# A change to a kernel

A Trainium2 kernel in raw Bass. Each change is traced through the code before it is run; then its result is given, and at the end why.

## The inputs

From the reference program:

~~~python
kernel_name = 'mk_gnn_ffn_d1_gnn_r8_297c6f'
~~~

The reference program's inputs, by name, type and shape:

~~~text
x: float32 [12500, 256]
src: int32 [200000]
dst: int32 [200000]
edge_weight: float32 [200000]
L0_gnn_weight: float32 [256, 256]
L0_gnn_b: float32 [256]
L0_ffn_gamma: float32 [256]
L0_ffn_beta: float32 [256]
L0_ffn_Wr: float32 [256, 8]
L0_ffn_br: float32 [8]
L0_ffn_W1: float32 [8, 256, 512]
L0_ffn_b1: float32 [8, 512]
L0_ffn_W2: float32 [8, 512, 256]
L0_ffn_b2: float32 [8, 256]
~~~

## The kernel

This version passes the check below. Parts that the changes do not touch are left out, as marked.

~~~python
from contextlib import ExitStack
import concourse.bass as bass
from concourse import mybir
F32 = mybir.dt.float32
I32 = mybir.dt.int32
U32 = mybir.dt.uint32
BF16 = mybir.dt.bfloat16
F16 = mybir.dt.float16
ALU = mybir.AluOpType
ACT = mybir.ActivationFunctionType
AX_X = mybir.AxisListType.X
P = 128
NODES, D = 12500, 256
EDGES = 200000
EXPERTS, HID = 8, 512
EPS = 1e-5
NT = -(-NODES // P)
TAIL = NODES - (NT - 1) * P
KD, KH = D // P, HID // P
# ... lines 20 to 24 left out
BINS = NT + 1
# ... lines 26 to 29 left out
SLOTT = STEPS * PER
NSLOT = SLOTT * P
FAR = 1 << 20
BEYOND = float(1 << 25)
EROWS = 2 * P
NE = (2 * NODES + EXPERTS * (EROWS - 1)) // EROWS
NE += NE % 2
FILLS = 16
ECAP = (-(-NODES // EROWS) + 1) * EROWS
ZERO_AT = EXPERTS * ECAP
LANES = 7
# ... lines 41 to 46 stand in the diff
    return i * len(steps) + steps.index(name) + 1
def rounds(eng, n, body):
    body(0)
    with eng.Fori(1, n - 1) as i:
        body(i)
    body(n - 1)
def is_first(i):
    return isinstance(i, int) and i == 0
def is_last(i, n):
    return isinstance(i, int) and i == n - 1
# ... lines 57 to 59 left out
POS = ("int", "row", "col", "addr", "rec")
RT_DVE = ("stats", "aggr", "rstd", "scaled", "xn")
# ... lines 62 to 77 stand in the diff
        def sem(name):
            return ctx.enter_context(nc.semaphore(name))
        def sem2(name):
            return [sem(f"{name}{i}") for i in range(2)]
        acc = sb("acc", [P, NT, D])
        flat = acc[:, :, :].rearrange("p t d -> p (t d)")
        wsize = EXPERTS * KD * HID // 2
        w1h, w1l = (flat[:, k * wsize:(k + 1) * wsize].bitcast(F16)
                    .rearrange("p (e k n) -> p e k n", e=EXPERTS, k=KD) for k in range(2))
        w2h, w2l = (flat[:, k * wsize:(k + 1) * wsize].bitcast(F16)
# ... lines 88 to 96 stand in the diff
        src_sb, dst_sb = (flat[:, k * COLS:(k + 1) * COLS].bitcast(I32) for k in range(2))
        ew_sb = flat[:, 2 * COLS:3 * COLS]
        ramp_i = flat[:, 3 * COLS:3 * COLS + SLOTT].bitcast(I32)
        late = recs_f.rearrange("p t w -> p (t w)")
        y_rt = late[:, 0:2 * LANES * D].rearrange("p (b s n) -> p b s n", b=2, s=LANES)
        xnT_rt = late[:, 2 * LANES * D:3 * LANES * D].rearrange("p (s n) -> p s n", s=LANES)
        stats_at = 3 * LANES * D
        mv_x1 = late[:, stats_at:stats_at + 2 * NT].rearrange("p (t w) -> p t w", w=2)
        std_x1, rstd_x1, shift_x1 = (late[:, stats_at + k * NT:stats_at + (k + 1) * NT] for k in range(2, 5))
        ended = late[0:1, stats_at:stats_at + NE * EXPERTS].rearrange("p (j e) -> p j e", e=EXPERTS)
        ex_xT = late[:, 0:4 * EROWS].bitcast(F16).rearrange("p (s n) -> p s n", s=2)
        ex_hh, ex_hl = (late[:, 4 * EROWS * (1 + k):4 * EROWS * (2 + k)].bitcast(F16)
                        .rearrange("p (s n) -> p s n", s=2) for k in range(2))
        fill = sb("fill", [P, SLOTT // FILLS, 4], I32)
# ... lines 111 to 117 stand in the diff
        onesf = sb("onesf", [P, P])
        ident = sb("ident", [P, P])
        ident16 = sb("ident16", [P, P], F16)
# ... lines 121 to 128 left out
        work = sb("work", [P, 4 * KD * HID])
        one_hots = BINS * PER // 2
        hot = work[:, 0:2 * one_hots].bitcast(BF16).rearrange("p (s b c) -> p s b c", s=2, b=BINS)
# ... lines 132 to 143 stand in the diff
        bintile_i = sb("bintile_i", [P, BINS], I32)
        bintile = sb("bintile", [P, BINS])
# ... lines 146 to 169 left out
        em8 = sb("em8", [P, EXPERTS])
        b1_rows = sb("b1_rows", [EXPERTS * KH, P])
        b1T = sb("b1T", [P, EXPERTS * KH])
        logits = sb("logits", [P, LANES, EXPERTS])
# ... lines 174 to 192 stand in the diff
        etile = sb("etile", [P, EXPERTS])
        eend = sb("eend", [P, EXPERTS])
# ... lines 195 to 202 stand in the diff
        def counts(b):
            return bank[b][:, 0:NG].rearrange("p (b c) -> p b c", c=GRP)
        def hot_of(sub, gidx):
            return hot[:, sub, :, GRP * gidx:GRP * gidx + GRP]
        s_src, s_edge, s_par = sem("s_src"), sem("s_edge"), sem("s_par")
# ... lines 208 to 213 stand in the diff
        s_mid, s_base, s_based, s_colT, s_ends, s_tbl = (sem(n) for n in (
            "s_mid", "s_base", "s_based", "s_colT", "s_ends", "s_tbl"))
        s_rank, s_read, s_count, s_red, s_pos = (sem(n) for n in (
            "s_rank", "s_read", "s_count", "s_red", "s_pos"))
        s_scat = sem2("s_scat")
        s_xin, s_ln_dve, s_ln_act, s_ln_pe, s_hst = (sem2(n) for n in (
            "s_xin", "s_ln_dve", "s_ln_act", "s_ln_pe", "s_hst"))
        s_recin = sem2("s_recin")
        s_row = [sem(f"s_row{k}") for k in range(PER)]
        s_pick, s_sum, s_acc = sem("s_pick"), sem("s_sum"), sem("s_acc")
        s_rt_dve, s_rt_act, s_rtT_pe, s_rtT_act, s_lg_pe, s_x1st = (sem(n) for n in (
# ... lines 225 to 240 stand in the diff
            eng.sem_inc(s_held[which], 1)
        def loads(eng, ap, top):
            return nc.values_load_multi_w_load_instructions(
                ap, engines=(eng.engine,), min_val=0, max_val=top, skip_runtime_bounds_check_because="a table of the program's own")[1]
# ... lines 245 to 250 left out
        def _(sp):
# ... lines 252 to 264 left out
            sp.wait_ge(s_zero, 2)
            part = SLOTT // FILLS
            grid = edges_sorted.rearrange("(p t) w -> p t w", p=P)
# ... lines 268 to 274 stand in the diff
                    n = TAIL if is_last(i, NP_) and sub else P
                    if not is_first(i):
                        sp.wait_ge(s_ln_dve[sub], done(LN_DVE, "norm", i - 1))
                    sp.dma_start(xin[0:n, sub, :], x_rows[bass.ds(t * P, n), :]).then_inc(s_xin[sub], 16)
                for sub in range(2):
                    t = 2 * i + sub
                    sp.wait_ge(s_ln_act[sub], done(LN_ACT, "h", i))
                    sp.dma_start(h_rows[bass.ds(t * P, P), :], h_out[:, sub, :]).then_inc(s_hst[sub], 16)
# ... lines 283 to 285 left out
            def sorted_step(i):
                for sub in range(2):
                    step = 2 * i + sub
                    if not is_first(i):
                        sp.wait_ge(s_sum, PER * (step - 1))
# ... lines 291 to 315 stand in the diff
            def expert_step(i):
# ... lines 317 to 346 stand in the diff
            g.iota(ramp_i, [[1, SLOTT]], base=0, channel_multiplier=0).then_inc(s_const, 1)
            g.iota(numbers[:, :, :], [[1, BINS], [0, PER]], base=0, channel_multiplier=0,
                   allow_small_or_imprecise_dtypes=True).then_inc(s_numbers, 1)
# ... lines 350 to 354 left out
            g.affine_select(out=tri[:, :], in_=tri[:, :], compare_op=ALU.is_gt, fill=0.0, base=0,
                            pattern=[[1, P]], channel_multiplier=-1).then_inc(s_const, 1)
            g.affine_select(out=rest[:, :], in_=rest[:, :], compare_op=ALU.is_ge, fill=0.0, base=0,
                            pattern=[[-1, P]], channel_multiplier=1).then_inc(s_const, 1)
            g.affine_select(out=ident[:, :], in_=ident[:, :], compare_op=ALU.not_equal, fill=1.0, base=0,
# ... lines 360 to 366 stand in the diff
                    held(pool, "pool", s_pos, done(POS, "rec", 2 * i + sub))
                    for k in range(PER):
                        pool.indirect_dma_start(
                            out=edges_sorted[:, :],
                            out_offset=bass.IndirectOffsetOnAxis(ap=addr[:, sub, k:k + 1], axis=0),
                            in_=rec_out[:, sub, k, :], in_offset=None,
                            bounds_check=NSLOT - 1, oob_is_err=False).then_inc(s_scat[sub], 16)
            rounds(pool, NP_, scatter_step)
            pool.wait_ge(s_cleared, 2)
            for sub in range(2):
                pool.wait_ge(s_hst[sub], 16 * NP_)
            def gather_step(i):
                for sub in range(2):
                    step = 2 * i + sub
                    held(pool, "pool", s_recin[sub], 16 * (i + 1))
                    for k in range(PER):
                        if k % 4 == 0 and not (is_first(i) and sub == 0):
                            held(pool, "pool", s_sum, PER * step - PER + k + 4)
                        pool.indirect_dma_start(
                            out=rows[:, k, :], out_offset=None, in_=h_rows[:, :],
                            in_offset=bass.IndirectOffsetOnAxis(ap=rec_in[:, sub, k, 0:1], axis=0),
                            bounds_check=NODES - 1, oob_is_err=False).then_inc(s_row[k], 16)
            rounds(pool, STEPS // 2, gather_step)
            def dispatch_turns(i):
# ... lines 391 to 419 stand in the diff
            pe.wait_ge(s_made, 7)
            pe.wait_ge(s_const, 9)
            def hist_step(i):
                for sub in range(2):
                    pe.wait_ge(s_hot, 2 * i + sub + 1)
                    for gidx in range(GRPS):
                        last = mm(counts(gidx % 2), ones[:, :], hot_of(sub, gidx),
                                  start=is_first(i) and sub == 0 and gidx < 2,
                                  stop=is_last(i, NP_) and sub == 1 and gidx >= GRPS - 2, skip_group_check=True)
                    last.then_inc(s_hist, 1)
            rounds(pe, NP_, hist_step)
            pe.wait_ge(s_ends, 1)
            mm(bank[2][0:NT, 0:1], binend[0:1, 0:NT], onesf[0:1, 0:1], start=True, stop=True).then_inc(s_colT, 1)
# ... lines 433 to 436 left out
            pe.wait_ge(s_past, 1)
# ... lines 438 to 442 left out
            def rank(t, sub, gidx):
                if gidx == 0:
                    pe.wait_ge(s_hot, t + (NT + 1))
# ... lines 446 to 451 left out
            def ln_T(i, sub):
                pe.wait_ge(s_ln_dve[sub], done(LN_DVE, "norm", i))
                for k in range(KD):
                    last = nc.tensor.transpose(bank[2 + sub][:, k * P:(k + 1) * P],
                                               normed[:, sub, k * P:(k + 1) * P], ident[:, :])
                last.then_inc(s_ln_pe[sub], 1)
            def ln_h(i, sub):
                pe.wait_ge(s_ln_act[sub], done(LN_ACT, "nT", i))
                for k in range(KD):
                    last = mm(bank[4 + sub][:, 0:D], normedT[:, sub, k * P:(k + 1) * P], gw_sb[:, k, :],
# ... lines 462 to 532 left out
            def turn_rows(i):
                for sub in range(2):
                    bT = bank[4 * sub][:, :].bitcast(F16).rearrange("p (q h n) -> p q h n", q=4, h=2)
                    pe.wait_ge(s_exin[sub], 16 * (i + 1))
                    for h in range(2):
                        for q in range(4):
                            last = nc.tensor.transpose(bT[:, q, h, :], ex_x[:, sub, h, q * P:(q + 1) * P],
# ... lines 540 to 542 left out
            def expert_step(i):
                exp = loads(pe, tile_expert[0:1, bass.ds(2 * i, 2)], EXPERTS - 1)
                for sub in range(2):
                    xT = ex_xT[:, sub, :].rearrange("p (w k n) -> p w k n", w=2, k=KD)
                    pe.wait_ge(s_exT_act[sub], i + 1)
                    for c in range(KH):
                        for k in range(KD):
                            w = [t[:, bass.ds(exp[sub], 1), k, c * P:(c + 1) * P].rearrange("p a n -> p (a n)")
                                 for t in (w1h, w1l)]
                            last = pairs_mm(bank[4 * sub + 1 + c // 2][:, c % 2 * EROWS:(c % 2 + 1) * EROWS],
# ... lines 553 to 557 left out
                for sub in range(2):
                    pe.wait_ge(s_ex_dve[sub], done(EX_DVE, "low_b", i))
                    for h in range(2):
                        for c in range(KH):
# ... lines 562 to 564 left out
                            last = pairs_mm(bank[4 * sub + 3][:, h * D:(h + 1) * D],
# ... lines 566 to 570 left out
        def _(act):
# ... lines 572 to 615 left out
            def y_of(turn, b):
                for k in range(LANES):
                    at = LANES * turn + k
# ... lines 619 to 624 stand in the diff
                    turn = 2 * i + b
                    act.wait_ge(s_rt_dve, done(RT_DVE, "aggr", turn))
                    a.activation(std_rt[:, :], mv_rt[:, :, 1], ACT.Sqrt, bias=eps[:, 0:1]).then_inc(s_rt_act, 1)
                    if not (is_last(i, TURNS // 2) and b):
# ... lines 629 to 634 stand in the diff
                    a.copy(pairs[:, b, :, 0:D], y_rt[:, b]).then_inc(s_rt_act, 1)
                    for k in range(0, LANES, 2):
                        n = min(2, LANES - k)
                        act.wait_ge(s_rtT_pe, lane_banks * turn + k // 2 + 1)
                        a.copy(xnT_rt[:, k:k + n, :],
# ... lines 640 to 655 stand in the diff
            def take_xT(i):
                for sub in range(2):
                    act.wait_ge(s_exT_pe[sub], i + 1)
                    a.copy(ex_xT[:, sub, :], bank[4 * sub][:, :].bitcast(F16)).then_inc(s_exT_act[sub], 1)
            take_xT(0)
            def expert_step(i):
                exp = loads(act, tile_expert[0:1, bass.ds(2 * i, 2)], EXPERTS - 1)
                for sub in range(2):
                    for half in range(2):
                        held(act, "act", s_ex_pe[sub], done(EX_PE, ("up_a", "up_b")[half], i))
                        for c in range(2 * half, 2 * half + 2):
                            last = a.activation(ex_h[:, sub, c * EROWS:(c + 1) * EROWS],
# ... lines 668 to 670 left out
                        last.then_inc(s_ex_act[sub], 1)
# ... lines 672 to 675 left out
        def _(dve):
            v = nc.vector
            link_count = [0]
            def link(ins, s=s_mid):
                link_count[0] += 1
                ins.then_inc(s, 1)
                dve.wait_ge(s, link_count[0])
            v.memset(src_sb[:, :], NT * P).then_inc(s_made, 1)
# ... lines 684 to 688 left out
            v.memset(xin[:, :, :], 0.0).then_inc(s_made, 1)
            v.memset(chosen[:, :, :], 0.0)
# ... lines 691 to 696 stand in the diff
            link(v.tensor_scalar(ramp_i[:, 0:COLS], src_sb[:, :], 7, None, ALU.arith_shift_right))
            v.tensor_copy(bins16[:, :], ramp_i[:, 0:COLS]).then_inc(s_recs, 1)
# ... lines 699 to 705 left out
            link(v.tensor_scalar(em8[:, :], ramp[:, 0:EXPERTS], float(EXPERTS), None, ALU.subtract))
            dve.wait_ge(s_const, 9)
# ... lines 708 to 714 stand in the diff
            def hist_step(i):
                for sub in range(2):
                    if not is_first(i):
# ... lines 718 to 720 left out
            dve.wait_ge(s_hist, NT)
# ... lines 722 to 738 left out
            v.tensor_scalar(past[0:NT, :], ramp[0:NT, :], endcol[0:NT, 0:1], None, ALU.is_ge).then_inc(s_past, 1)
            quarter = SLOTT // 4
            for q in range(4):
                dve.wait_ge(s_tbl, 4)
                v.tensor_scalar(tile_bin[0:1, q * quarter:(q + 1) * quarter], bank[3 + q][0:1, 0:quarter],
                                float(NT - 1), None, ALU.min).then_inc(s_tbl, 1)
# ... lines 745 to 823 left out
            def stats_turn(i):
                for k in range(LANES):
                    last = v.bn_stats(stats_rt[:, k, :], acc[:, bass.ds(LANES * i + k, 1), :]
                                      .rearrange("p a d -> p (a d)"))
                last.then_inc(s_stats, 1)
                held(dve, "dve", s_stats, 3 * i + 1)
                for k in range(LANES):
                    last = v.bn_aggr(mv_rt[:, k, :], stats_rt[:, k, :])
                last.then_inc(s_stats, 1)
                dve.wait_ge(s_stats, 3 * i + 2)
                v.tensor_copy(mv_x1[:, bass.ds(LANES * i, LANES), :], mv_rt[:, :, :]).then_inc(s_stats, 1)
            rounds(dve, TURNS, stats_turn)
            dve.wait_ge(s_stats, 3 * TURNS)
# ... lines 837 to 840 left out
            v.scalar_tensor_tensor(out=shift_x1[:, :], in0=mv_x1[:, :, 0], scalar=-1.0, in1=rstd_x1[:, :],
                                   op0=ALU.mult, op1=ALU.mult).then_inc(s_scale, 1)
            def over_experts(ap):
                return ap.unsqueeze(2).broadcast_to([P, LANES, EXPERTS])
            def over_lanes(ap):
                return ap.unsqueeze(1).broadcast_to([P, LANES, EXPERTS])
            def low_parts(turn, b):
                dve.wait_ge(s_rt_act, done(RT_ACT, "high", turn))
                v.tensor_tensor(pairs[:, b, :, D:HL], y_rt[:, b], pairs[:, b, :, 0:D], ALU.subtract).then_inc(s_low, 1)
            def top_two(turn, last_turn):
                def top(name, ins):
                    ins.then_inc(s_top, 1)
                    dve.wait_ge(s_top, done(TOP, name, turn))
                def largest(c, values):
                    n = c + 1
# ... lines 856 to 863 stand in the diff
                    logits[:, :, :], bank[4][:, 0:LANES * EXPERTS].rearrange("p (t e) -> p t e", e=EXPERTS),
                    over_lanes(br_sb[:, :]), ALU.add))
                largest(0, logits[:, :, :])
                top("masked", v.scalar_tensor_tensor(out=masked[:, :, :], in0=hots[:, 0], scalar=-HUGE,
                                                     in1=logits[:, :, :], op0=ALU.mult, op1=ALU.add))
                largest(1, masked[:, :, :])
                if last_turn:
                    v.tensor_scalar(hots[:, :, LANES - 1, :], hots[:, :, LANES - 1, :], valid[:, 0:1], None,
# ... lines 872 to 880 stand in the diff
                    dve.wait_ge(s_place, done(PLACE, name, turn))
                dve.wait_ge(s_prefix, turn + 1)
                counted = bank[5][:, 0:(LANES + 1) * EXPERTS].rearrange("p (t e) -> p t e", e=EXPERTS)
                place("slot", v.tensor_tensor(slot[:, :, :], counted[:, 0:LANES, :], over_lanes(taken[:, :]), ALU.add))
                v.tensor_tensor(taken[:, :], taken[:, :], counted[:, LANES, :], ALU.add).then_inc(s_place, 1)
                place("own", v.tensor_tensor(own[:, :, :, :], hots[:, :, :, :],
                                             slot[:, :, :].unsqueeze(1).broadcast_to([P, 2, LANES, EXPERTS]), ALU.mult))
                place("sum", v.tensor_reduce(own_slot[:, :, :], own[:, :, :, :], AX_X, ALU.add))
# ... lines 889 to 895 stand in the diff
                    v.scalar_tensor_tensor(out=low[:, e].rearrange("p k n -> p (k n)"), in0=w_in[:, e % 2, n, :],
                                           scalar=WSCALE, in1=high[:, e].rearrange("p k n -> p (k n)"),
                                           op0=ALU.mult, op1=ALU.subtract).then_inc(s_wlow, 1)
            def router_turns(i):
                for b in range(2):
                    turn = 2 * i + b
                    first_turn = is_first(i) and b == 0
                    def lanes(one):
                        for k in range(LANES):
                            last = one(k)
                        last.then_inc(s_rt_dve, 1)
                    def stats_of(k):
                        dve.wait_ge(s_y, LANES * turn + k + 1)
# ... lines 909 to 915 left out
                    dve.wait_ge(s_rt_act, done(RT_ACT, "std", turn))
                    v.reciprocal(rstd_rt[:, :], std_rt[:, :]).then_inc(s_rt_dve, 1)
                    dve.wait_ge(s_rt_dve, done(RT_DVE, "rstd", turn))
# ... lines 919 to 921 left out
                    dve.wait_ge(s_rt_dve, done(RT_DVE, "scaled", turn))
# ... lines 923 to 940 left out
            router_turns(TURNS // 2 - 1)
            low_parts(TURNS - 1, 1)
            for e in range(2, 4):
# ... lines 944 to 950 stand in the diff
            link(v.tensor_scalar(count[:, :], count[:, :], float(EROWS - 1), None, ALU.add))
# ... lines 952 to 962 left out
            link(v.tensor_reduce(tile_sum[:, :], ended, AX_X, ALU.add))
            link(v.tensor_tensor(tile_sum[:, :], tile_sum[:, :], steps, ALU.add))
            link(v.tensor_scalar(tile_block[:, :], tile_sum[:, :], float(ZERO_AT // EROWS), None, ALU.min))
# ... lines 966 to 989 stand in the diff
                        dve.wait_ge(s_ex_act[sub], done(EX_ACT, ("gelu_a", "gelu_b")[half], i))
                        v.tensor_copy(ex_hh[:, sub, part], ex_h[:, sub, part]).then_inc(s_ex_dve[sub], 1)
                        dve.wait_ge(s_ex_dve[sub], done(EX_DVE, ("high_a", "high_b")[half], i))
                        v.tensor_tensor(ex_hl[:, sub, part], ex_h[:, sub, part], ex_hh[:, sub, part],
# ... lines 994 to 1032 stand in the diff
    import numpy as _np
    import concourse.bacc as _bacc
# ... lines 1035 to 1046 left out
~~~

## The check

Each version is built for the chip and then run in the instruction-level simulator with its race detector on. The run must end, and the outputs must be finite and agree with the reference within bounds. A version can fail by a data race, a semaphore race, a deadlock, NaN or inf, wrong values, a read of memory that it has not written, or a refusal by the build. The simulator fills memory that was never written with NaN and refuses most reads of bytes that still belong to an earlier tile. The race detector takes semaphore waits and drains, with what follows from them, as order. Queue order serves between TensorE's matmuls and transposes, except in the row-tile case below; on another engine it does not order a compute instruction's write after an earlier compute instruction's read, whatever the distance. It also counts as data races, when nothing orders them, two engines on one PSUM bank and 32-partition quadrant, reads included; two matmuls from different row tiles of one tiling mode into one bank and quadrant; and two Pool instructions in which different Q7 cores both read or both write the same 16 partitions, the cores being counted from each operand's start partition. A wait on an engine's compute instruction covers its earlier compute instructions. Most reads of SBUF or PSUM bytes last written under another tensor's name are refused, padding included.

## Change 1, to the kernel above

~~~diff
--- before.py
+++ after.py
@@ -41,6 +41,8 @@
 TURNS = NT // LANES
 assert TURNS * LANES == NT and TURNS % 2 == 0
 HL = 2 * D
+NOTE = 4
+ROW = HL // 2 + NOTE
 WSCALE = 64.0
 HUGE = 3.0e38
 def done(steps, name, i):
@@ -62,16 +64,15 @@
 RT_ACT = ("std", "high")
 TOP = ("logits", "max1", "equal1", "number1", "first1", "hot1", "masked",
        "max2", "equal2", "number2", "first2", "hot2", "chosen")
-PLACE = ("slot", "taken", "own", "sum", "int", "keep")
+PLACE = ("slot", "taken", "own", "sum", "int")
+GATES = ("node", "next", "first", "total", "gate1", "gate2")
 EX_PE = ("up_a", "up_b", "down")
 EX_ACT = ("gelu_a", "gelu_b")
-EX_DVE = ("high_a", "low_a", "high_b", "low_b", "y")
+EX_DVE = ("high_a", "low_a", "high_b", "low_b", "y", "gated")
 def gnn_moe(nc, x, src, dst, edge_weight, gw, gb, gamma, beta, wr, br, w1, b1, w2, b2, out):
     h_rows = nc.dram_tensor("h_rows", (NT * P, D), F32).ap()
     edges_sorted = nc.dram_tensor("edges_sorted", (NSLOT, 4), I32).ap()
-    x1_rows = nc.dram_tensor("x1_rows", (NT * P, D), F32).ap()
-    expert_in = nc.dram_tensor("expert_in", (ZERO_AT + EROWS, HL), F16).ap()
-    expert_out = nc.dram_tensor("expert_out", (NE * EROWS, D), F32).ap()
+    expert_in = nc.dram_tensor("expert_in", (ZERO_AT + EROWS, ROW), I32).ap()
     with ExitStack() as ctx:
         def sb(name, shape, dt=F32):
             return ctx.enter_context(nc.sbuf_tensor(name, shape, dt))
@@ -88,9 +89,6 @@
                     .rearrange("p (e k n) -> p e k n", e=EXPERTS, k=KH) for k in range(2, 4))
         b2_sb = flat[:, 4 * wsize:4 * wsize + EXPERTS * D].rearrange("p (e n) -> p e n", e=EXPERTS)
         assert 4 * wsize + EXPERTS * D <= NT * D
-        csize = 2 * LANES * D
-        got1, got2, x1_in, summed = (flat[:, k * csize:(k + 1) * csize]
-                                     .rearrange("p (b s n) -> p b s n", b=2, s=LANES) for k in range(4))
         recs = sb("recs", [P, COLS, 4], I32)
         recs_f = recs[:, :, :].bitcast(F32)
         bins16 = sb("bins16", [P, COLS], BF16)
@@ -111,7 +109,7 @@
         fill_f = fill[:, :, :].bitcast(F32)
         ramp = sb("ramp", [P, SLOTT])
         past = sb("past", [P, SLOTT], BF16)
-        zeros = sb("zeros", [P, EROWS // P * HL], F16)
+        empty = sb("empty", [P, EROWS // P, ROW], I32)
         tri = sb("tri", [P, P], BF16)
         rest = sb("rest", [P, P], BF16)
         ones = sb("ones", [P, P], BF16)
@@ -132,12 +130,16 @@
         numbers = work[:, 2 * one_hots:3 * one_hots].bitcast(BF16).rearrange("p (b c) -> p b c", b=BINS)
         prod = work[:, 3 * one_hots:3 * one_hots + 2 * BINS * GRP].rearrange("p (s b c) -> p s b c", s=2, b=BINS)
         w_in = work[:, :].rearrange("p (b w n) -> p b w n", b=2, w=2)
+        ex_row = work[:, 0:4 * ROW].rearrange("p (s h n) -> p s h n", s=2, h=2)
+        ex_words = work[:, 0:4 * ROW].bitcast(I32).rearrange("p (s h n) -> p s h n", s=2, h=2)
+        ex_x = work[:, 0:4 * ROW].bitcast(F16).rearrange("p (s h n) -> p s h n", s=2, h=2)
         rows = sb("rows", [P, PER, D])
         rows_flat = rows[:, :, :].rearrange("p k d -> p (k d)")
-        pairs = rows_flat[:, 0:2 * LANES * D].bitcast(F16).rearrange("p (b s n) -> p b s n", b=2, s=LANES)
+        pairs = rows_flat[:, 0:2 * LANES * ROW].bitcast(F16).rearrange("p (b s n) -> p b s n", b=2, s=LANES)
+        notes = rows_flat[:, 0:2 * LANES * ROW].rearrange("p (b s n) -> p b s n", b=2, s=LANES)[:, :, :, D:ROW]
+        row_words = rows_flat[:, 0:2 * LANES * ROW].bitcast(I32).rearrange("p (b s n) -> p b s n", b=2, s=LANES)
         ex_h = rows_flat[:, 0:8 * EROWS].rearrange("p (s n) -> p s n", s=2)
         ex_y = rows_flat[:, 8 * EROWS:12 * EROWS].rearrange("p (s h n) -> p s h n", s=2, h=2)
-        ex_x = rows_flat[:, 12 * EROWS:16 * EROWS].bitcast(F16).rearrange("p (s h n) -> p s h n", s=2, h=2)
         totals, base = (rows_flat[:, k * CHAINS * BINS:(k + 1) * CHAINS * BINS]
                         .rearrange("p (c b) -> p c b", c=CHAINS) for k in range(2))
         binsum = sb("binsum", [P, BINS])
@@ -174,19 +176,21 @@
         masked = sb("masked", [P, LANES, EXPERTS])
         hots = sb("hots", [P, 2, LANES, EXPERTS])
         vals = sb("vals", [P, 2, LANES])
-        first = sb("first", [P, LANES])
+        first = sb("first", [P, 2, LANES])
+        node = sb("node", [P, LANES])
         chosen = sb("chosen", [P, LANES + 1, EXPERTS], BF16)
         slot = sb("slot", [P, LANES, EXPERTS])
         own = sb("own", [P, 2, LANES, EXPERTS])
         own_slot = sb("own_slot", [P, 2, LANES])
         taken = sb("taken", [P, EXPERTS])
         taken_i = sb("taken_i", [1, EXPERTS], I32)
-        slots_f = sb("slots_f", [P, 2, NT])
-        part = sb("part", [P, 2, NT])
-        near = sb("near", [P, 2, NT])
-        slots = sb("slots", [P, 2, NT], I32)
         slot_st = sb("slot_st", [P, 2, 2, LANES], I32)
-        gate = sb("gate", [P, NT, 2])
+        note = sb("note", [P, 2, 2, NOTE])
+        is_top = sb("is_top", [P, 2, 2])
+        gate_top = sb("gate_top", [P, 2, 2])
+        gate_second = sb("gate_second", [P, 2, 2])
+        gate = sb("gate", [P, 2, 2])
+        node_st = sb("node_st", [P, 2, 2], I32)
         gap = sb("gap", [P, EXPERTS])
         count = sb("count", [P, EXPERTS])
         etile_i = sb("etile_i", [P, EXPERTS], I32)
@@ -195,8 +199,9 @@
         tile_sum = sb("tile_sum", [1, NE])
         tile_expert = sb("tile_expert", [1, NE], I32)
         tile_block = sb("tile_block", [1, NE], I32)
-        dn = sb("dn", [P, NT])
-        den = sb("den", [P, NT])
+        less = sb("less", [P, LANES])
+        ratio = sb("ratio", [P, LANES])
+        total = sb("total", [P, LANES])
         bank = [ctx.enter_context(nc.psum_tensor(f"bank{i}", [P, 512], F32)) for i in range(8)]
         NG = GRP * BINS
         assert NG <= 512
@@ -208,6 +213,8 @@
         s_const, s_made, s_recs = sem("s_const"), sem("s_made"), sem("s_recs")
         s_fill, s_zero, s_zeroed = sem("s_fill"), sem("s_zero"), sem("s_zeroed")
         s_stats, s_scale, s_stdx = sem("s_stats"), sem("s_scale"), sem("s_stdx")
+        s_gates, s_note, s_pass = sem("s_gates"), sem2("s_note"), sem("s_pass")
+        s_less, s_ratio = sem("s_less"), sem("s_ratio")
         s_top, s_place, s_prefix, s_valid, s_tail = (sem(n) for n in (
             "s_top", "s_place", "s_prefix", "s_valid", "s_tail"))
         s_hot, s_hist = sem("s_hot"), sem("s_hist")
@@ -225,16 +232,14 @@
             "s_rt_dve", "s_rt_act", "s_rtT_pe", "s_rtT_act", "s_lg_pe", "s_x1st"))
         s_y, s_low = sem("s_y"), sem("s_low")
         s_b1, s_b1T, s_b1c, s_b2 = sem("s_b1"), sem("s_b1T"), sem("s_b1c"), sem("s_b2")
-        s_exp, s_past, s_etab = sem("s_exp"), sem("s_past"), sem("s_etab")
+        s_past, s_etab = sem("s_past"), sem("s_etab")
         s_disp = sem2("s_disp")
         s_win, s_whigh, s_wlow = sem2("s_win"), sem("s_whigh"), sem("s_wlow")
         s_exin, s_ex_pe, s_ex_act, s_ex_dve, s_exst = (
             sem2("s_exin"), sem2("s_ex_pe"), sem2("s_ex_act"), sem2("s_ex_dve"), sem2("s_exst"))
         s_exT_pe, s_exT_act = sem2("s_exT_pe"), sem2("s_exT_act")
-        s_cx, s_cidx, s_cg, s_cdve, s_out = (sem2(n) for n in (
-            "s_cx", "s_cidx", "s_cg", "s_cdve", "s_out"))
         s_numbers = sem("s_numbers")
-        s_gate, s_cleared = sem("s_gate"), sem("s_cleared")
+        s_cleared = sem("s_cleared")
         s_held = {n: sem(f"s_held_{n}") for n in ("pool", "act", "dve")}
         def held(eng, which, s, value):
             eng.wait_ge(s, value)
@@ -268,7 +273,7 @@
             for k in range(FILLS):
                 sp.dma_start(grid[:, k * part:(k + 1) * part, :], fill[:, :, :]).then_inc(s_fill, 16)
             sp.dma_start(expert_in[ZERO_AT:ZERO_AT + EROWS, :].rearrange("(p t) d -> p (t d)", p=P),
-                         zeros[:, :]).then_inc(s_zeroed, 16)
+                         empty[:, :, :].rearrange("p t d -> p (t d)")).then_inc(s_zeroed, 16)
             def node_tile(i):
                 for sub in range(2):
                     t = 2 * i + sub
@@ -291,25 +296,26 @@
                     sp.dma_start(rec_in[:, sub, :, :],
                                  grid[:, bass.ds(step * PER, PER), :]).then_inc(s_recin[sub], 16)
             rounds(sp, STEPS // 2, sorted_step)
-            x1_grid = x1_rows.rearrange("(t p) d -> p t d", p=P)
+            out_grid = out[0:(NT - 1) * P, :].rearrange("(t p) d -> p t d", p=P)
             sp.wait_ge(s_acc, SLOTT)
             for k in range(LANES):
-                sp.dma_start(x1_grid[:, k * TURNS:(k + 1) * TURNS, :],
-                             acc[:, k * TURNS:(k + 1) * TURNS, :]).then_inc(s_x1st, 16)
+                n = min(TURNS, NT - 1 - k * TURNS)
+                sp.dma_start(out_grid[:, k * TURNS:k * TURNS + n, :],
+                             acc[:, k * TURNS:k * TURNS + n, :]).then_inc(s_x1st, 16)
+            sp.dma_start(out[(NT - 1) * P:NODES, :], acc[0:TAIL, NT - 1, :]).then_inc(s_x1st, 16)
             sp.wait_ge(s_tail, 1)
             tails = loads(sp, taken_i[0:1, :], ZERO_AT - EROWS)
             for e in range(EXPERTS):
                 sp.dma_start(expert_in[bass.ds(tails[e], EROWS), :].rearrange("(p t) d -> p (t d)", p=P),
-                             zeros[:, :]).then_inc(s_zeroed, 16)
+                             empty[:, :, :].rearrange("p t d -> p (t d)")).then_inc(s_zeroed, 16)
             for b in range(2):
                 sp.wait_ge(s_disp[b], 32 * LANES * (TURNS // 2))
             sp.wait_ge(s_zeroed, 16 * (EXPERTS + 1))
             sp.wait_ge(s_etab, 1)
             in_grid = expert_in.rearrange("(t h p) d -> p t h d", p=P, h=2)
-            out_grid = expert_out.rearrange("(t p) d -> p t d", p=P)
             def load_rows(i, sub):
                 block_at = loads(sp, tile_block[0:1, bass.ds(2 * i + sub, 1)], ZERO_AT // EROWS)[0]
-                sp.dma_start(ex_x[:, sub], in_grid[:, bass.ds(block_at, 1), :, :]
+                sp.dma_start(ex_words[:, sub], in_grid[:, bass.ds(block_at, 1), :, :]
                              .rearrange("p a h d -> p (a h) d")).then_inc(s_exin[sub], 16)
             for sub in range(2):
                 load_rows(0, sub)
@@ -317,30 +323,9 @@
                 if not is_last(i, NE // 2):
                     for sub in range(2):
                         sp.wait_ge(s_exT_pe[sub], i + 1)
+                        sp.wait_ge(s_note[sub], i + 1)
                         load_rows(i + 1, sub)
-                for sub in range(2):
-                    sp.wait_ge(s_ex_dve[sub], done(EX_DVE, "y", i))
-                    sp.dma_start(out_grid[:, bass.ds(2 * (2 * i + sub), 2), :], ex_y[:, sub])\
-                        .then_inc(s_exst[sub], 16)
             rounds(sp, NE // 2, expert_step)
-            for sub in range(2):
-                sp.wait_ge(s_exst[sub], 16 * (NE // 2))
-            out_full = out[0:(NT - 1) * P, :].rearrange("(t p) d -> p t d", p=P)
-            def combine_turns(i):
-                for b in range(2):
-                    if not is_first(i):
-                        sp.wait_ge(s_cdve[b], 2 * LANES * i)
-                    sp.dma_start(x1_in[:, b], x1_grid[:, bass.ds(LANES * (2 * i + b), LANES), :])\
-                        .then_inc(s_cx[b], 16)
-                for b in range(2):
-                    n = LANES - 1 if is_last(i, TURNS // 2) and b else LANES
-                    sp.wait_ge(s_cdve[b], 2 * LANES * (i + 1))
-                    sp.dma_start(out_full[:, bass.ds(LANES * (2 * i + b), n), :], summed[:, b, 0:n, :])\
-                        .then_inc(s_out[b], 16)
-            rounds(sp, TURNS // 2, combine_turns)
-            sp.dma_start(out[(NT - 1) * P:NODES, :], summed[0:TAIL, 1, LANES - 1, :]).then_inc(s_out[1], 16)
-            sp.wait_ge(s_out[0], 16 * (TURNS // 2))
-            sp.wait_ge(s_out[1], 16 * (TURNS // 2) + 16)
         @block.gpsimd
         def _(pool):
             g = nc.gpsimd
@@ -360,7 +345,8 @@
                             pattern=[[-1, P]], channel_multiplier=1).then_inc(s_const, 1)
             g.affine_select(out=valid[:, :], in_=valid[:, :], compare_op=ALU.is_ge, fill=0.0, base=TAIL - 1,
                             pattern=[[0, 1]], channel_multiplier=-1).then_inc(s_const, 1)
-            g.memset(zeros[:, :], 0.0).then_inc(s_zero, 1)
+            g.iota(node[:, :], [[P, LANES]], base=0, channel_multiplier=1,
+                   allow_small_or_imprecise_dtypes=True).then_inc(s_numbers, 1)
             pool.wait_ge(s_fill, 16 * FILLS)
             def scatter_step(i):
                 for sub in range(2):
@@ -391,29 +377,32 @@
                 for b in range(2):
                     turn = 2 * i + b
                     held(pool, "pool", s_low, turn + 1)
-                    held(pool, "pool", s_place, done(PLACE, "int", turn))
+                    held(pool, "pool", s_gates, done(GATES, "gate2", turn))
                     for k in range(LANES):
                         n = TAIL if is_last(i, TURNS // 2) and b and k == LANES - 1 else P
                         for c in range(2):
                             pool.indirect_dma_start(
                                 out=expert_in[:, :],
                                 out_offset=bass.IndirectOffsetOnAxis(ap=slot_st[0:n, b, c, k:k + 1], axis=0),
-                                in_=pairs[0:n, b, k, :], in_offset=None,
+                                in_=row_words[0:n, b, k, :], in_offset=None,
                                 bounds_check=ZERO_AT - 1, oob_is_err=False).then_inc(s_disp[b], 16)
             rounds(pool, TURNS // 2, dispatch_turns)
+            pool.wait_ge(s_x1st, 16 * (LANES + 1))
+            def add_step(i):
+                for sub in range(2):
+                    held(pool, "pool", s_ex_dve[sub], done(EX_DVE, "gated", i))
+                    if sub:
+                        held(pool, "pool", s_exst[0], 32 * (i + 1))
+                    elif not is_first(i):
+                        held(pool, "pool", s_exst[1], 32 * i)
+                    for h in range(2):
+                        pool.indirect_dma_start(
+                            out=out[:, :], out_offset=bass.IndirectOffsetOnAxis(ap=node_st[:, sub, h:h + 1], axis=0),
+                            in_=ex_y[:, sub, h, :], in_offset=None, compute_op=ALU.add,
+                            bounds_check=NODES - 1, oob_is_err=False).then_inc(s_exst[sub], 16)
+            rounds(pool, NE // 2, add_step)
             for sub in range(2):
-                pool.wait_ge(s_exst[sub], 16 * (NE // 2))
-            def fetch_turns(i):
-                for b in range(2):
-                    held(pool, "pool", s_cidx[b], i + 1)
-                    for k in range(LANES):
-                        n = TAIL if is_last(i, TURNS // 2) and b and k == LANES - 1 else P
-                        for c, got in enumerate((got1, got2)):
-                            pool.indirect_dma_start(
-                                out=got[0:n, b, k, :], out_offset=None, in_=expert_out[:, :],
-                                in_offset=bass.IndirectOffsetOnAxis(ap=slot_st[0:n, b, c, k:k + 1], axis=0),
-                                bounds_check=NE * EROWS - 1, oob_is_err=False).then_inc(s_cg[b], 16)
-            rounds(pool, TURNS // 2, fetch_turns)
+                pool.wait_ge(s_exst[sub], 32 * (NE // 2))
         @block.tensor
         def _(pe):
             mm = nc.tensor.matmul
@@ -619,6 +608,9 @@
                     a.activation(y_rt[:, b, k, :], acc[:, bass.ds(at, 1), :].rearrange("p a d -> p (a d)"),
                                  ACT.Identity, bias=shift_x1[:, bass.ds(at, 1)],
                                  scale=rstd_x1[:, bass.ds(at, 1)]).then_inc(s_y, 1)
+            def ratio_of(turn):
+                act.wait_ge(s_less, turn + 1)
+                a.activation(ratio[:, :], less[:, :], ACT.Exp).then_inc(s_ratio, 1)
             y_of(0, 0)
             def router_turns(i):
                 for b in range(2):
@@ -629,6 +621,8 @@
                         if not (is_first(i) and b == 0):
                             held(act, "act", s_low, turn)
                         y_of(turn + 1, 1 - b)
+                    if not (is_first(i) and b == 0):
+                        ratio_of(turn - 1)
                     if not is_first(i):
                         held(act, "act", s_disp[b], 32 * LANES * i)
                     act.wait_ge(s_rt_dve, done(RT_DVE, "xn", turn))
@@ -640,16 +634,15 @@
                                bank[k // 2][:, 0:n * D].rearrange("p (s n) -> p s n", s=n)).then_inc(s_rtT_act, 1)
                     if is_last(i, TURNS // 2):
                         if b == 0:
-                            act.wait_ge(s_x1st, 16 * LANES)
+                            act.wait_ge(s_x1st, 16 * (LANES + 1))
                             act.wait_ge(s_y, LANES * 2 * i)
                             act.dma_start(b2_sb, b2.partition_broadcast(P)).then_inc(s_b2, 16)
                         for e in range(2 * b, 2 * b + 2):
                             next_weights(e)
             rounds(act, TURNS // 2, router_turns)
+            ratio_of(TURNS - 1)
             for e in range(4, EXPERTS):
                 next_weights(e)
-            act.wait_ge(s_exp, 1)
-            a.activation(den[:, :], dn[:, :], ACT.Exp).then_inc(s_exp, 1)
             act.wait_ge(s_etab, 1)
             act.wait_ge(s_wlow, 2 * EXPERTS)
             act.wait_ge(s_b1c, 1)
@@ -691,6 +684,8 @@
             link(v.memset(fill[:, :, :], 0))
             v.memset(fill_f[:, :, 1], 2.0 * P)
             v.memset(fill[:, :, 0], FAR).then_inc(s_zero, 1)
+            link(v.memset(empty[:, :, :], 0))
+            v.memset(empty[:, :, :].bitcast(F32)[:, :, D:D + 1], float(FAR)).then_inc(s_zero, 1)
             dve.wait_ge(s_const, 1)
             link(v.tensor_copy(ramp[:, :], ramp_i))
             dve.wait_ge(s_src, 32)
@@ -708,7 +703,7 @@
             link(v.tensor_copy(ident16[:, :], ident[:, :]))
             v.sem_inc(s_cleared, 1)
             dve.wait_ge(s_par, 16 * 6)
-            dve.wait_ge(s_numbers, 1)
+            dve.wait_ge(s_numbers, 2)
             def one_hot(t, sub):
                 cols = bins16[:, bass.ds(PER * t, PER)].unsqueeze(1).broadcast_to([P, BINS, PER])
                 v.tensor_tensor(hot[:, sub, :, :], numbers[:, :, :], cols, ALU.is_equal).then_inc(s_hot, 1)
@@ -856,8 +851,8 @@
                     top(f"max{n}", v.tensor_reduce(vals[:, c, :], values, AX_X, ALU.max))
                     top(f"equal{n}", v.tensor_tensor(hots[:, c], values, over_experts(vals[:, c, :]), ALU.is_equal))
                     top(f"number{n}", v.tensor_tensor(hots[:, c], hots[:, c], over_lanes(em8[:, :]), ALU.mult))
-                    top(f"first{n}", v.tensor_reduce(first[:, :], hots[:, c], AX_X, ALU.min))
-                    top(f"hot{n}", v.tensor_tensor(hots[:, c], over_lanes(em8[:, :]), over_experts(first[:, :]),
+                    top(f"first{n}", v.tensor_reduce(first[:, c, :], hots[:, c], AX_X, ALU.min))
+                    top(f"hot{n}", v.tensor_tensor(hots[:, c], over_lanes(em8[:, :]), over_experts(first[:, c, :]),
                                                    ALU.is_equal))
                 dve.wait_ge(s_lg_pe, turn + 1)
                 top("logits", v.tensor_tensor(
@@ -872,9 +867,7 @@
                                     ALU.mult).then_inc(s_valid, 1)
                     dve.wait_ge(s_valid, 1)
                 v.tensor_tensor(chosen[:, 0:LANES, :], hots[:, 0], hots[:, 1], ALU.add).then_inc(s_top, 1)
-                less = v.tensor_tensor(dn[:, bass.ds(LANES * turn, LANES)], vals[:, 1, :], vals[:, 0, :], ALU.subtract)
-                if last_turn:
-                    less.then_inc(s_exp, 1)
+                v.tensor_tensor(less[:, :], vals[:, 1, :], vals[:, 0, :], ALU.subtract).then_inc(s_less, 1)
             def places(turn, b, earlier):
                 def place(name, ins):
                     ins.then_inc(s_place, 1)
@@ -889,7 +882,15 @@
                 if earlier is not None:
                     held(dve, "dve", s_disp[b], 32 * LANES * earlier)
                 v.tensor_copy(slot_st[:, b], own_slot[:, :, :]).then_inc(s_place, 1)
-                v.tensor_copy(slots_f[:, :, bass.ds(LANES * turn, LANES)], own_slot[:, :, :]).then_inc(s_place, 1)
+                v.tensor_copy(notes[:, b, :, 0], node[:, :]).then_inc(s_gates, 1)
+                v.tensor_scalar(node[:, :], node[:, :], float(LANES * P), None, ALU.add).then_inc(s_gates, 1)
+                v.tensor_copy(notes[:, b, :, 1], first[:, 0, :]).then_inc(s_gates, 1)
+                dve.wait_ge(s_ratio, turn + 1)
+                v.tensor_scalar(total[:, :], ratio[:, :], 1.0, None, ALU.add).then_inc(s_gates, 1)
+                dve.wait_ge(s_gates, done(GATES, "total", turn))
+                v.reciprocal(notes[:, b, :, 2], total[:, :]).then_inc(s_gates, 1)
+                dve.wait_ge(s_gates, done(GATES, "gate1", turn))
+                v.tensor_tensor(notes[:, b, :, 3], notes[:, b, :, 2], ratio[:, :], ALU.mult).then_inc(s_gates, 1)
             def low_weights(e):
                 for n, (high, low) in enumerate(((w1h, w1l), (w2h, w2l))):
                     dve.wait_ge(s_whigh, 2 * e + n + 1)
@@ -944,7 +945,7 @@
                 low_weights(e)
             top_two(TURNS - 1, True)
             places(TURNS - 1, 1, TURNS // 2 - 1)
-            dve.wait_ge(s_place, done(PLACE, "keep", TURNS - 1))
+            dve.wait_ge(s_place, done(PLACE, "int", TURNS - 1))
             v.tensor_copy(taken_i[:, :], taken[0:1, :]).then_inc(s_tail, 1)
             link(v.tensor_scalar(gap[:, :], em8[:, :], float(EXPERTS), float(ECAP), ALU.add, ALU.mult))
             link(v.tensor_tensor(count[:, :], taken[:, :], gap[:, :], ALU.subtract))
@@ -966,24 +967,23 @@
             v.sem_inc(s_etab, 1)
             for e in range(4, EXPERTS):
                 low_weights(e)
-            link(v.tensor_scalar(gap[:, :], gap[:, :], -float(EROWS), None, ALU.mult))
-            link(v.tensor_copy(near[:, :, :], slots_f[:, :, :]))
-            for e in range(1, EXPERTS):
-                link(v.tensor_scalar(part[:, :, :], slots_f[:, :, :], float(e * ECAP), gap[:, e - 1:e],
-                                     ALU.is_ge, ALU.mult))
-                link(v.tensor_tensor(near[:, :, :], near[:, :, :], part[:, :, :], ALU.add))
-            link(v.tensor_copy(slots[:, :, :], near[:, :, :]))
-            dve.wait_ge(s_exp, 2)
-            link(v.tensor_scalar(dn[:, :], den[:, :], 1.0, None, ALU.add))
-            link(v.reciprocal(gate[:, :, 0], dn[:, :]))
-            v.tensor_tensor(gate[:, :, 1], gate[:, :, 0], den[:, :], ALU.mult).then_inc(s_gate, 1)
-            def stage_slots(turn, b):
-                return v.tensor_copy(slot_st[:, b], slots[:, :, bass.ds(LANES * turn, LANES)])
             dve.wait_ge(s_wlow, 2 * EXPERTS)
             dve.wait_ge(s_b2, 16)
             dve.wait_ge(s_etab, 1)
             def expert_step(i):
                 exp = loads(dve, tile_expert[0:1, bass.ds(2 * i, 2)], EXPERTS - 1)
+                for sub in range(2):
+                    dve.wait_ge(s_exin[sub], 16 * (i + 1))
+                    v.tensor_copy(note[:, sub], ex_row[:, sub, :, D:ROW]).then_inc(s_note[sub], 1)
+                    dve.wait_ge(s_note[sub], i + 1)
+                    v.tensor_scalar(is_top[:, sub, :], note[:, sub, :, 1], em8[:, bass.ds(exp[sub], 1)], None,
+                                    ALU.is_equal).then_inc(s_pass, 1)
+                dve.wait_ge(s_pass, 4 * i + 2)
+                v.tensor_tensor(gate_top[:, :, :], is_top[:, :, :], note[:, :, :, 2], ALU.mult).then_inc(s_pass, 1)
+                v.scalar_tensor_tensor(out=gate_second[:, :, :], in0=is_top[:, :, :], scalar=1.0, in1=note[:, :, :, 3],
+                                       op0=ALU.subtract, op1=ALU.mult).then_inc(s_pass, 1)
+                dve.wait_ge(s_pass, 4 * i + 4)
+                v.tensor_tensor(gate[:, :, :], gate_top[:, :, :], gate_second[:, :, :], ALU.subtract)
                 for sub in range(2):
                     for half in range(2):
                         part = slice(half * 2 * EROWS, (half + 1) * 2 * EROWS)
@@ -994,39 +994,19 @@
                                         ALU.subtract).then_inc(s_ex_dve[sub], 1)
                 for sub in range(2):
                     if not is_first(i):
-                        dve.wait_ge(s_exst[sub], 16 * i)
+                        held(dve, "dve", s_exst[sub], 32 * i)
                     dve.wait_ge(s_ex_pe[sub], done(EX_PE, "down", i))
                     v.scalar_tensor_tensor(
                         out=ex_y[:, sub], in0=bank[4 * sub + 3][:, :].rearrange("p (h n) -> p h n", h=2),
                         scalar=1.0 / WSCALE, in1=b2_sb[:, bass.ds(exp[sub], 1), :].broadcast_to([P, 2, D]),
                         op0=ALU.mult, op1=ALU.add).then_inc(s_ex_dve[sub], 1)
+                    v.tensor_copy(node_st[:, sub, :], note[:, sub, :, 0])
+                    dve.wait_ge(s_ex_dve[sub], done(EX_DVE, "y", i))
+                    for h in range(2):
+                        last = v.tensor_scalar(ex_y[:, sub, h, :], ex_y[:, sub, h, :], gate[:, sub, h:h + 1], None,
+                                               ALU.mult)
+                    last.then_inc(s_ex_dve[sub], 1)
             rounds(dve, NE // 2, expert_step)
-            dve.wait_ge(s_gate, 1)
-            for b in range(2):
-                dve.wait_ge(s_disp[b], 32 * LANES * (TURNS // 2))
-                stage_slots(b, b).then_inc(s_cidx[b], 1)
-            def combine_turns(i):
-                for b in range(2):
-                    turn = 2 * i + b
-                    n = LANES * i
-                    dve.wait_ge(s_cx[b], 16 * (i + 1))
-                    dve.wait_ge(s_cg[b], 32 * LANES * (i + 1))
-                    if not is_first(i):
-                        dve.wait_ge(s_out[b], 16 * i)
-                    for k in range(LANES):
-                        v.scalar_tensor_tensor(out=x1_in[:, b, k, :], in0=got1[:, b, k, :],
-                                               scalar=gate[:, bass.ds(LANES * turn + k, 1), 0],
-                                               in1=x1_in[:, b, k, :], op0=ALU.mult, op1=ALU.add)\
-                            .then_inc(s_cdve[b], 1)
-                    dve.wait_ge(s_cdve[b], 2 * n + LANES)
-                    for k in range(LANES):
-                        v.scalar_tensor_tensor(out=summed[:, b, k, :], in0=got2[:, b, k, :],
-                                               scalar=gate[:, bass.ds(LANES * turn + k, 1), 1],
-                                               in1=x1_in[:, b, k, :], op0=ALU.mult, op1=ALU.add)\
-                            .then_inc(s_cdve[b], 1)
-                    if not is_last(i, TURNS // 2):
-                        stage_slots(turn + 2, b).then_inc(s_cidx[b], 1)
-            rounds(dve, TURNS // 2, combine_turns)
 _INS = ['x', 'src', 'dst', 'edge_weight', 'L0_gnn_weight', 'L0_gnn_b', 'L0_ffn_gamma', 'L0_ffn_beta',
         'L0_ffn_Wr', 'L0_ffn_br', 'L0_ffn_W1', 'L0_ffn_b1', 'L0_ffn_W2', 'L0_ffn_b2']
 def kernel(**inputs):
~~~

### Trace

1. Hunks in order.
- Constants: NOTE = 4, ROW = 512//2 + 4 = 260 words. PLACE loses "keep", GATES is new with six names, EX_DVE gains "gated".
- DRAM: x1_rows and expert_out go; expert_in becomes I32 with 260 words a row.
- SBUF views of acc (got1, got2, x1_in, summed) go. zeros becomes empty [P, 2, 260] I32.
- ex_row, ex_words and ex_x are views of work[0:1040]; ex_x leaves rows_flat. pairs, notes and row_words view rows_flat[0:3640].
- Small tensors: first gets a c axis and gate becomes [P, 2, 2]; node, note, is_top, gate_top, gate_second, node_st, less, ratio and total are new.
- Semaphores: s_gates, s_note, s_pass, s_less and s_ratio arrive; s_exp, s_gate and the s_c* and s_out ones go.
- SP: acc is stored into out (7 grid pieces plus a tail), empty fills the tails, load_rows writes ex_words, and the combine goes.
- Pool: node iota; dispatch waits on gate2; add_step accumulates into out.
- ACT: ratio_of replaces the late Exp. b2 waits for 16*8.
- DVE: empty memsets, s_numbers 2, less, notes, note and gate in expert_step, scaling of ex_y; the combine goes.

2. Sizes and views. NT = 98, TAIL = 84, TURNS = 14. rows formerly held views up to 16*EROWS = 4096 words, so 3640 fits. work has 4*2*512 = 4096 words, so 1040 fits. A row of 260 words is 520 F16: 0:256 is high, 256:512 is low, and words 256 to 259 are the note. That agrees with ex_x[..., q*P] for q up to 3. The transposes read only the first 512 halves.

3. Store of acc. For k = 0..5, n = 14; for k = 6, n = min(14, 97 - 84) = 13. Column 97 goes out with 84 rows. That makes 8 DMAs, or 128 increments, and both waits use 16*(LANES+1) = 128. The pool's first add waits for it, so the base rows have landed. This count closes.

4. Empty rows. memset of 0, link, then FAR = 2^20 as float in word 256. s_zero reaches 2 with the fill memset; the old pool memset increment is gone and `sp.wait_ge(s_zero, 2)` still matches. Word 256 converted to I32 exceeds NODES-1, so those rows are skipped. s_numbers gets two pool increments and DVE waits for 2.

5. Does the ratio handshake lock? ACT does ratio_of(turn-1) in turn, after y_of(turn+1). It needs s_less = turn, from top_two(turn-1). DVE's places(turn-1) waits s_ratio = turn. If DVE finishes "aggr" of turn and low_parts(turn-1) first, it runs through. The loop order lies in left-out lines 909 to 915 and 923 to 940, but the epilogue (router_turns, low_parts, top_two, places for TURNS-1) shows top_two and places trailing, with ratio_of(13) after the ACT rounds. Nothing printed shows a cycle. ACT's held s_disp[b] for turn t needs dispatch of t-2, which needs ratio(t-2), issued in t-1: available.

6. Notes. GATES gets increments for node, next, first, total, gate1 and gate2: six, done(GATES, "total", t) = 6t+3. notes[:, b] is overwritten only after the held wait on s_disp[b]. node is read by the copy and rewritten in place by the next instruction without a wait between: `v.tensor_copy(notes[:, b, :, 0], node[:, :])` and then `v.tensor_scalar(node[:, :], node[:, :], ...)`. Is this a write after a read on one engine with nothing ordering it? By the check's wording, queue order does not order a write after an earlier read on DVE. The same form stands in the passing code: `slot` reads taken and the next line writes taken, but there place("slot") waits. Here no wait separates the two. This is a candidate race in every turn. The Trainium skill says the next VectorE instruction does not start until the pipe empties, but that one that is not held starts earlier; it does not give this as a fence.

7. Where ex_x now lives. w_in = work viewed as b=2, w=2, 1024 words each; w_in[:, 0, 0] is work[0:1024], w_in[:, 0, 1] starts at 1024. ex_words[:, 0] is work[0:520], ex_words[:, 1] is work[520:1040]. What orders the row loads behind the weights? SP's path to load_rows(0, sub) waits s_tail, s_disp[b] = 1568, s_zeroed = 16*9 and s_etab = 1. These lines are all printed, and no s_wlow wait is among them.

8. The other side. DVE prints `v.sem_inc(s_etab, 1)` and then `for e in range(4, EXPERTS): low_weights(e)`. low_weights(4) reads `w_in[:, e % 2, n, :]`, with e = 4 and n = 0: work[0:1024]. It comes after the increment that frees SP. e = 6 uses the same half again, after a new weight DMA from next_weights. DVE waits s_wlow = 16 only later, before expert_step, and ACT likewise; SP never does. s_disp, s_zeroed and s_tail come from dispatch and fills, none following low_weights(4). Step 1's move took ex_x out of rows_flat, where it did not meet w_in.

9. Follow it. Once s_etab is 1, SP issues the DMA of expert rows into work[0:520]. DVE reads work[0:1024] as weights for expert 4, and the weight DMA for expert 6 writes the same words. Nothing orders them on any schedule: a write against a read, and a write against a write. The values could also go wrong, but the race detector sees the unordered pair regardless.

10. Remaining places. SP reloads ex_words after s_exT_pe and s_note, the only readers. s_pass: two is_top (4i+2), then gate_top and gate_second (4i+4). note[:, 1] is rewritten after the wait on s_note[0], which covers the earlier node_st copy. Adds of sub 0 and sub 1 alternate through s_exst; within one sub both halves belong to one expert, so nodes are distinct. ex_y and node_st are rewritten after held s_exst = 32i.

11. Forecast. The row load into work, concurrent with weights 4 to 7, is unordered for certain; the node copy and increment of step 6 is a second candidate of the same kind, met earlier if the detector counts it. No build refusal or cycle is visible. The version should fail as a data race.

Verdict before the run: it fails with a data race (chance of passing: 4 in 100).

### Result

The version failed with a data race.

~~~text
RaceCondition: Single-core race (core 0)
WRITE(work) without proper synchronization with prior op READ(work) which is DVE instruction #6349, but this WRITE is only synchronized with DVE instructions through #6344. The current op is SDMA packets on HWDGE queue of SP (qSPDynamicHW) engines 0,1,2,3,4,5,6,7,8,9,10,11,12,13,14,15 (#346 on engine 0).
Prior Instruction I-7377 : DVE TensorScalarPtr wait:S[s_whigh]>=13 out=[dt.float16@acc_set+14336:[[50176, 128], [1, 1024]]] in=[dt.float32@work_set:[[4096, 128], [1, 1024]], 64, dt.float16@acc_set+6144:[[50176, 128], [1, 1024]]] op0=AluOpType.mult reverse0=False op1=AluOpType.subtract reverse1=False apply_transpose=False is_tensor_scalar_addr=False is_scalar_tensor_tensor=True is_tensor_tensor_scan=False negate_second_output=False  update:S[s_wlow]++1
Current Instruction I-256 :  SP DMACopy out=[dt.int32@work_set:[[4096, 128], [260, 2], [1, 260]], R64[SP_bcreg0_lo:SP_bcreg0_hi]] in=[dt.int32@expert_in_set:R[SP_tmp_254][[260, 128], [33280, 2], [1, 260]], R64[SP_bcreg0_lo:SP_bcreg0_hi]] queue=qSPDynamicHW mode=Copy oob_is_err=True cce_op=AluOpType.bypass single_packet=False ant_dge_precooked=True  update:S[s_exin0]+=16
~~~

## Trying a fix

Steps 7 to 9 found it: WRITE(work) is the s_exin0 row load; READ(work) is DVE #6349, wait s_whigh>=13, hence low_weights(6), n = 0, past #6344. SP needs s_wlow at 16. Step 6's unordered `node` rewrite is the same slip, so it gets a wait too.

~~~diff
--- before.py
+++ after.py
@@ -313,4 +313,5 @@
             sp.wait_ge(s_zeroed, 16 * (EXPERTS + 1))
             sp.wait_ge(s_etab, 1)
+            sp.wait_ge(s_wlow, 2 * EXPERTS)
             in_grid = expert_in.rearrange("(t h p) d -> p t h d", p=P, h=2)
             def load_rows(i, sub):
@@ -884,4 +885,5 @@
                 v.tensor_copy(slot_st[:, b], own_slot[:, :, :]).then_inc(s_place, 1)
                 v.tensor_copy(notes[:, b, :, 0], node[:, :]).then_inc(s_gates, 1)
+                dve.wait_ge(s_gates, done(GATES, "node", turn))
                 v.tensor_scalar(node[:, :], node[:, :], float(LANES * P), None, ALU.add).then_inc(s_gates, 1)
                 v.tensor_copy(notes[:, b, :, 1], first[:, 0, :]).then_inc(s_gates, 1)
~~~

The sixteenth s_wlow increment follows every DVE read of w_in and, through s_whigh, ACT's reads and the weight loads. Neither depends on SP after s_etab, so no cycle appears. The node wait counts an increment already issued before it. The remaining risk is a second fault in the expert loop, which the first run never reached, chiefly the accumulating writes into out or the left-out lines. Chance of passing: 77 in 100.

The patched version passed the check.

The run confirms that the row load needed order behind the weight reads; it was not run on a chip. The `s_wlow` wait cures the fault. Its count of 16 also holds the first row loads behind the DVE reads for expert 7, which lie in the other half of `work`; the last DVE read of the shared words is covered by a count of 14. A DVE wait for 16 placed where `v.sem_inc(s_etab, 1)` now stands would deadlock, because the last eight increments of `s_wlow` come from `low_weights` calls behind it. The increment itself would have to move behind those calls and a wait for them or an explicit drain. That ACT's reads and the weight loads are covered rests on left-out `next_weights`. The `node` hunk was not tested alone.

## Why change 1 failed

The deciding rule is the check's: a DMA write and another engine's read of the same bytes need an order that follows from semaphore waits or drains, and a wait on an engine's compute instruction covers that instruction and the engine's earlier compute instructions, not its later ones. Before the change the rows lay at `rows_flat[:, 12 * EROWS:16 * EROWS]`, apart from the weights. A chip could be harmed too (not run): the skill's overview calls unsynchronised access to the same memory a real hazard, and rows could be read as weights.

The trace in hindsight. The forecast was right. Steps 7 to 9 decided it. Step 9 named both e = 4 and e = 6.

Step 6 is false in "done(GATES, "total", t) = 6t+3": "total" has index 3, so the value is 6t + 4. Its suspicion about `node`, read by the copy and then rewritten in place, was left open. The failing run came to the expert row load, which waits for all dispatches, without reporting that pair in any earlier turn. That disagrees with the printed rule on writes after reads, and no printed line explains it. The patched version orders the pair, so its pass does not decide the point, and the chip stays unsettled.

Step 5 leaned on left-out DVE lines; the pass settles that no deadlock arises in the patched version. The weight DMA in step 9 sits in left-out `next_weights`. Step 8 is loose in saying that `s_tail` comes from dispatch and fills: DVE's copy into `taken_i` increments it, still ahead of `low_weights(4)`, so the conclusion stands.

To carry over. When a buffer is moved onto a shared scratch tensor, list every other view of those words. Check that the new writer is ordered after every earlier read and write through them, including work that an engine issues after the semaphore increment the writer waits on, and that any later use of the other views is ordered after the new accesses.
